# A change to a kernel

A Trainium2 kernel in Tile for eight cores. Each change is traced through the code before it is run; then its result is given, and at the end why.

## The inputs

From the reference program:

~~~python
kernel_name = 'mk_adj_resnorm_d1_adj_r2_d3861d'
~~~

The reference program's inputs, by name, type and shape, before any split over the cores:

~~~text
x: bfloat16 [32, 256, 128]
adj: bfloat16 [32, 256, 256]
L0_gnn_w_se: bfloat16 [3, 128]
L0_gnn_b_se: bfloat16 [3]
L0_gnn_conv1_w: bfloat16 [128, 128, 1]
L0_gnn_bn1_g: bfloat16 [128]
L0_gnn_bn1_b: bfloat16 [128]
L0_gnn_bn1_m: bfloat16 [128]
L0_gnn_bn1_v: bfloat16 [128]
L0_gnn_conv2_w: bfloat16 [128, 128, 17]
L0_gnn_bn2_g: bfloat16 [128]
L0_gnn_bn2_b: bfloat16 [128]
L0_gnn_bn2_m: bfloat16 [128]
L0_gnn_bn2_v: bfloat16 [128]
L0_gnn_w_msg: bfloat16 [128, 128]
L0_gnn_b_msg: bfloat16 [128]
L0_gnn_w_ih: bfloat16 [384, 256]
L0_gnn_b_ih: bfloat16 [384]
L0_gnn_w_hh: bfloat16 [384, 128]
L0_gnn_b_hh: bfloat16 [384]
~~~

## The kernel

This version passes the check below.

~~~python
import concourse.bass as bass
import concourse.tile as tile
from concourse import mybir
from concourse.libnrt import PhysicalAddress, get_dma_mask_from_physical, logical_to_physical_core_id
from concourse.masks import make_identity
ACT = mybir.ActivationFunctionType
ALU = mybir.AluOpType
AX = mybir.AxisListType
BF = mybir.dt.bfloat16
F32 = mybir.dt.float32
I32 = mybir.dt.int32
NB, N, D, TAPS = 4, 256, 128, 17
T = NB * N
EPS = 1e-5
def input_shard_spec():
    eight = ("core_a", "core_b", "hbm")
    return {"x": (eight, None, None), "adj": (eight, None, None)}
def kernel(tc, ins, outs):
    nc = tc.nc
    I = {k.replace("L0_gnn_", ""): v for k, v in ins.items()}
    out = outs[0]
    ET = mybir.EngineType
    with (
        tc.sbuf_pool(name="sb", bufs=1) as P,
        tc.tile_pool(name="ps", bufs=1, space=bass.MemoryType.PSUM) as PS,
        nc.allow_non_contiguous_dma("bias columns"),
    ):
        y = P.tile([128, NB, 2, D], BF, name="y")
        gather = [P.tile([128, 8, 2 * D], BF, name=f"gather{b}") for b in range(NB)]
        with tc.manual_schedule(engines={ET.PE, ET.Activation, ET.DVE, ET.Pool, ET.SP}):
            compute(tc, nc, I, P, PS, y, gather, out)
def compute(tc, nc, I, P, PS, y, gather, out):
    V = nc.vector
    col = lambda a: a.rearrange("(g p) -> p g", p=128)
    cb = P.tile([128, 16], BF, name="cb")
    xT = P.tile([128, T], BF, name="xT")
    nc.sync.dma_start_transpose(xT[:], I["x"].rearrange("b n d -> (b n) d"))
    wmr = P.tile([128, D], BF, name="wmr")
    nc.scalar.dma_start(out=wmr[:], in_=I["w_msg"][:, :])
    w2 = P.tile([128, D, TAPS], BF, name="w2")
    nc.scalar.dma_start(out=w2[:, 0:64, :], in_=I["conv2_w"][:, 0:64, :])
    nc.scalar.dma_start(out=cb[:, 6:7], in_=col(I["bn1_b"]))
    nc.scalar.dma_start(out=w2[:, 64:128, :], in_=I["conv2_w"][:, 64:128, :])
    ri = P.tile([128, 1], I32, name="ri")
    nc.gpsimd.iota(ri[:], [[0, 1]], base=0, channel_multiplier=1)
    rel = P.tile([128, 128], I32, name="rel")
    nc.gpsimd.iota(rel[:], [[1, 128]], base=0, channel_multiplier=-1)
    wser = P.tile([3, D], BF, name="wser")
    nc.gpsimd.dma_start(out=wser[:], in_=I["w_se"][:, :])
    nc.gpsimd.dma_start(out=cb[:, 0:1], in_=col(I["bn1_v"]))
    nc.gpsimd.dma_start(out=cb[:, 2:3], in_=col(I["bn1_g"]))
    nc.gpsimd.dma_start(out=cb[:, 4:5], in_=col(I["bn1_m"]))
    nc.gpsimd.dma_start(out=cb[:, 1:2], in_=col(I["bn2_v"]))
    w1T = P.tile([128, D], BF, name="w1T")
    nc.sync.dma_start_transpose(w1T[:], I["conv1_w"].rearrange("o i k -> o (i k)"))
    nc.sync.dma_start(out=cb[:, 5:6], in_=col(I["bn2_m"]))
    nc.sync.dma_start(out=cb[:, 7:8], in_=col(I["bn2_b"]))
    nc.sync.dma_start(out=cb[:, 3:4], in_=col(I["bn2_g"]))
    bmsg = P.tile([128, D], BF, name="bmsg")
    nc.sync.dma_start(out=bmsg[:], in_=I["b_msg"].rearrange("(r d) -> r d", r=1).broadcast_to([128, D]))
    adjT = P.tile([128, 2, NB * N], BF, name="adjT")
    nc.sync.dma_start_transpose(adjT[:], I["adj"].rearrange("b n m -> (b n) m"))
    whT = P.tile([128, 3 * D], BF, name="whT")
    nc.sync.dma_start_transpose(whT[:], I["w_hh"][:, :])
    wiT = P.tile([128, 2, 3 * D], BF, name="wiT")
    nc.sync.dma_start_transpose(wiT[:], I["w_ih"][:, :])
    warm = P.tile([128, 512], BF, name="warm")
    V.memset(warm[:], -1.0)
    ident = P.tile([128, 128], BF, name="ident")
    V.tensor_single_scalar(ident[:], rel[:], 0, op=ALU.is_equal)
    ones = P.tile([128, 128], BF, name="ones")
    nc.gpsimd.memset(ones[:], 1.0)
    mhalf = P.tile([128, 2], F32, name="mhalf")
    nc.gpsimd.memset(mhalf[:], -0.5)
    leps = P.tile([128, 1], F32, name="leps")
    nc.gpsimd.memset(leps[:], (EPS / D) ** 0.5)
    eps = P.tile([128, 1], F32, name="eps")
    nc.gpsimd.memset(eps[:], EPS)
    wa = P.tile([1, 1], F32, name="wa")
    nc.scalar.activation(wa[:], warm[0:1, 0:1], ACT.Exp)
    wp = PS.tile([128, 512], F32, name="wp", tag="c", bufs=2)
    def spin(n, cols=512):
        for _ in range(n):
            nc.tensor.matmul(wp[:, 0:cols], warm[:, 0:128], warm[:, 0:cols], start=True, stop=True)
    spin(6)
    rm = P.tile([128, 1], I32, name="rm")
    V.tensor_single_scalar(rm[:], ri[:], 31, op=ALU.bitwise_and)
    rf = P.tile([128, 1], F32, name="rf")
    V.tensor_copy(rf[:], rm[:])
    K = P.tile([128, 16], F32, name="K")
    kc = lambda i: K[:, i : i + 1]
    isS, g2, g5, g8, g11, neg, loN, cN, t1, cM, oneM, isS2 = [kc(i) for i in range(12)]
    V.tensor_single_scalar(isS, rf[:], 2.5, op=ALU.is_lt)
    V.tensor_single_scalar(g2, rf[:], 2.5, op=ALU.is_gt)
    V.tensor_single_scalar(g5, rf[:], 5.5, op=ALU.is_gt)
    V.tensor_single_scalar(g8, rf[:], 8.5, op=ALU.is_gt)
    V.tensor_single_scalar(g11, rf[:], 11.5, op=ALU.is_gt)
    V.tensor_scalar(neg, isS, 1.0, None, op0=ALU.subtract)
    V.tensor_sub(loN, g5, g8)
    V.tensor_sub(oneM, g2, g8)
    V.tensor_scalar(isS2, isS, 2.0, None, op0=ALU.mult)
    V.scalar_tensor_tensor(t1, g5, -1.0, loN, op0=ALU.mult, op1=ALU.subtract)
    V.tensor_scalar(cN, t1, 1.0, None, op0=ALU.add)
    V.scalar_tensor_tensor(t1, g11, -2.0, g8, op0=ALU.mult, op1=ALU.add)
    V.tensor_add(cM, t1, isS2)
    b1 = P.tile([128, 1], F32, name="b1")
    trs = PS.tile([128, 4], BF, name="trs", tag="t", bufs=2)
    nc.tensor.transpose(trs[:, 0:3], wser[:], ident[0:3, 0:3])
    trm = PS.tile([128, D], BF, name="trm", tag="c", bufs=2)
    nc.tensor.transpose(trm[:], wmr[:], ident[:])
    wS = P.tile([128, 11, 3], BF, name="wS")
    V.tensor_copy(wS[:], trs[:, 0:3].unsqueeze(1).broadcast_to([128, 11, 3]))
    wmT = P.tile([128, D], BF, name="wmT")
    V.tensor_copy(wmT[:], trm[:])
    wSf = wS[:].rearrange("p a c -> p (a c)")
    sp = PS.tile([128, N], F32, name="sp", tag="g", bufs=4)
    for b in range(NB):
        nc.tensor.matmul(sp[32 * b : 32 * b + 32, :], wSf[:, 0:32], xT[:, b * N : (b + 1) * N], start=True, stop=True)
    ve = P.tile([128, 2], F32, name="ve")
    rs = P.tile([128, 2], F32, name="rs")
    sc = P.tile([128, 2], F32, name="sc")
    bb = P.tile([128, 2], F32, name="bb")
    def bn_scale(i):
        k = slice(i, i + 1)
        nc.gpsimd.tensor_scalar(ve[:, k], cb[:, k], EPS, None, op0=ALU.add)
        nc.gpsimd.tensor_tensor(rs[:, k], ve[:, k], mhalf[:, k], op=ALU.pow)
        nc.gpsimd.tensor_mul(sc[:, k], cb[:, 2 + i : 3 + i], rs[:, k])
    bn_scale(0)
    nc.gpsimd.tensor_mul(b1[:], cb[:, 4:5], sc[:, 0:1])
    nc.gpsimd.tensor_sub(b1[:], cb[:, 6:7], b1[:])
    cen = P.tile([128, 128], BF, name="cen")
    V.tensor_scalar(cen[:], ident[:], -1.0 / D, None, op0=ALU.add)
    cen2 = P.tile([128, 128], BF, name="cen2")
    V.tensor_scalar(cen2[:], cen[:], 2.0, None, op0=ALU.mult)
    cenm = P.tile([128, 128], BF, name="cenm")
    V.tensor_scalar(cenm[:], cen[:], -1.0, None, op0=ALU.mult)
    msg = P.tile([128, 8, D], BF, name="msg")
    pm = []
    def message(k):
        if k % 4 == 0:
            pm.append(PS.tile([128, 4, D], F32, name="pm", tag="t", bufs=2))
        nc.tensor.matmul(pm[k // 4][:, k % 4, :], xT[:, k * 128 : (k + 1) * 128], wmT[:], start=(k % 4 == 0), stop=False, skip_group_check=True)
    for k in range(3):
        message(k)
    h = P.tile([128, NB, 2, N // 2], BF, name="h")
    hp = []
    def conv1(i):
        p = PS.tile([128, 512], F32, name="p1", tag="g", bufs=4)
        nc.tensor.matmul(p[:], w1T[:], xT[:, i * 512 : (i + 1) * 512], start=True, stop=True)
        hp.append(p)
    conv1(0)
    for k in range(3, 8):
        message(k)
    def conv1_out(i):
        nc.scalar.activation(h[:, 2 * i : 2 * i + 2].rearrange("p b c j -> p b j c"), hp[i][:].rearrange("p (b j c) -> p b j c", b=2, c=2), ACT.Relu, bias=b1[:], scale=sc[:, 0:1])
    conv1_out(0)
    sb = P.tile([128, N], BF, name="sbf")
    V.tensor_copy(sb[:], sp[:])
    u = P.tile([128, N], BF, name="u")
    V.tensor_scalar(u[:], sb[:], neg, isS, op0=ALU.mult, op1=ALU.add)
    pq = P.tile([128, N], F32, name="pq")
    V.tensor_mul(pq[:], u[:], sb[:])
    fh = P.tile([128, N], BF, name="fh")
    tn = P.tile([128, N], F32, name="tn")
    tm = P.tile([128, N], F32, name="tm")
    V.tensor_copy(fh[:], pq[:])
    nc.gpsimd.tensor_scalar(tn[:], pq[:], loN, g8, op0=ALU.mult, op1=ALU.add)
    nc.gpsimd.tensor_scalar(tm[:], pq[:], g11, oneM, op0=ALU.mult, op1=ALU.add)
    bn_scale(1)
    nc.gpsimd.tensor_mul(bb[:, 1:2], cb[:, 5:6], sc[:, 1:2])
    nc.gpsimd.tensor_sub(bb[:, 1:2], cb[:, 7:8], bb[:, 1:2])
    nc.gpsimd.dma_start(out=cb[:, 8:11], in_=col(I["b_ih"]))
    nc.gpsimd.dma_start(out=cb[:, 11:14], in_=col(I["b_hh"]))
    gb = P.tile([128, 4], F32, name="gb")
    def gate_bias():
        nc.gpsimd.tensor_add(gb[:, 0:2], cb[:, 8:10], cb[:, 11:13])
        nc.gpsimd.tensor_scalar(gb[:, 1:2], gb[:, 1:2], -1.0, None, op0=ALU.mult)
        nc.gpsimd.tensor_copy(gb[:, 2:3], cb[:, 10:11])
        nc.gpsimd.tensor_copy(gb[:, 3:4], cb[:, 13:14])
    fn = P.tile([128, N], BF, name="fn")
    fm = P.tile([128, N], BF, name="fm")
    w2T = P.tile([128, TAPS, D], BF, name="w2T")
    wP = P.tile([128, 9, D], BF, name="wP")
    wQ = P.tile([128, 9, D], BF, name="wQ")
    hs = P.tile([128, NB, N // 2], BF, name="hs")
    taps = list(range(0, TAPS, 2)) + list(range(1, TAPS, 2))
    for g, (k0, kn) in enumerate(((0, 3), (3, 3), (6, 3), (9, 4), (13, 4))):
        p = PS.tile([128, 4, D], BF, name="pw", **(dict(tag="g", bufs=4) if g < 3 else dict(tag="c", bufs=2)))
        for k in range(k0, k0 + kn):
            nc.tensor.transpose(p[:, k - k0, :], w2[:, :, taps[k]], ident[:])
        if g == 0:
            V.tensor_copy(w2T[:, k0 : k0 + kn, :], p[:, 0:kn, :])
            V.tensor_add(hs[:, 0:2], h[:, 0:2, 0, :], h[:, 0:2, 1, :])
        elif g == 2:
            V.tensor_copy(w2T[:, k0 : k0 + kn, :], p[:, 0:kn, :])
        else:
            nc.scalar.copy(w2T[:, k0 : k0 + kn, :], p[:, 0:kn, :])
    V.scalar_tensor_tensor(fn[:], fh[:], cN, tn[:], op0=ALU.mult, op1=ALU.add)
    V.tensor_sub(wP[:, 0:4, :], w2T[:, 9:13, :], w2T[:, 0:4, :])
    V.tensor_scalar(wP[:, 8, :], w2T[:, 8, :], -1.0, None, op0=ALU.mult)
    V.tensor_sub(wP[:, 4:8, :], w2T[:, 13:17, :], w2T[:, 4:8, :])
    V.scalar_tensor_tensor(fm[:], fh[:], cM, tm[:], op0=ALU.mult, op1=ALU.add)
    V.tensor_sub(wQ[:, 1:9, :], w2T[:, 9:17, :], w2T[:, 1:9, :])
    V.tensor_scalar(wQ[:, 0, :], w2T[:, 0, :], -1.0, None, op0=ALU.mult)
    xc = P.tile([128, T], BF, name="xc")
    conv_p = {0: [PS.tile([128, 2, N // 2], F32, name="pT0", tag="g", bufs=4)]}
    conv1(1)
    conv1_out(1)
    H = N // 2
    def conv2(b0, nb, part, between=None):
        bs = slice(b0, b0 + nb)
        if part == "T" and b0:
            conv_p[b0] = [PS.tile([128, nb, H], F32, name="pT", tag="c", bufs=2)]
        elif b0 == 3 or part == "P":
            pc = PS.tile([128, 2 if b0 < 3 else 1, nb, H], F32, name="p" + part, tag="c", bufs=2)
            conv_p[b0] += [pc[:, 0]] if b0 == 3 else [pc[:, 0], pc[:, 1], pc]
        if part == "T":
            dst, w, src = conv_p[b0][0][:], w2T, hs[:, bs, :]
        else:
            c = "PQ".index(part)
            dst, w, src = conv_p[b0][1 + c], (wP, wQ)[c], h[:, bs, 1 - c, :]
        for m in range(-4, 5):
            if m == 1 and between:
                between()
            lo, hi = max(0, -m), min(H, H - m)
            nc.tensor.matmul(dst[:, :, lo:hi], w[:, m + 4, :], src[:, :, lo + m : hi + m], start=(m == -4 and (b0 == 3 or part != "Q")), stop=(m == 4), skip_group_check=True)
    tx = {}
    def conv_t(b0, nb):
        t = P.tile([128, nb, H], F32, name="tsb", bufs=2)
        nc.scalar.activation(t[:], conv_p[b0][0][:], ACT.Identity, bias=bb[:, 1:2], scale=sc[:, 1:2])
        tx[b0] = P.tile([128, 2, nb, H], F32, name="tx", bufs=2)
        xv = xT[:, b0 * N : (b0 + nb) * N].rearrange("p (b j c) -> p c b j", b=nb, c=2)
        nc.gpsimd.tensor_add(tx[b0][:], xv, t[:].unsqueeze(1).broadcast_to([128, 2, nb, H]))
    def conv_out(b0, nb):
        xo = xc[:, b0 * N : (b0 + nb) * N].rearrange("p (b j c) -> p c b j", b=nb, c=2)
        a = P.tile([128, 2, nb, H], F32 if nb == 2 else BF, name=f"ca{nb}", bufs=2)
        V.scalar_tensor_tensor(a[:], conv_p[b0][3][:], sc[:, 1:2], tx[b0][:], op0=ALU.mult, op1=ALU.add)
        if nb == 2:
            nc.scalar.activation(xo, a[:], ACT.Relu)
        else:
            V.tensor_relu(xo, a[:])
    half = {}
    def conv_half(b, c):
        a = half[b, c] = P.tile([128, H], BF, name="cah", bufs=2)
        V.scalar_tensor_tensor(a[:], conv_p[b][1 + c][:, 0, :], sc[:, 1:2], tx[b][:, c, 0, :], op0=ALU.mult, op1=ALU.add)
    def half_out(b, c):
        V.tensor_relu(xc[:, b * N + c : (b + 1) * N : 2], half[b, c][:])
    def msg_bias(i):
        row = slice(64 * i, 64 * i + 1)
        nc.tensor.matmul(pm[i][:], ones[row, :], bmsg[row, :].unsqueeze(1).broadcast_to([1, 4, D]), start=False, stop=True, skip_group_check=True)
        if i == 0:
            nc.scalar.activation(msg[:, 0:4, :], pm[0][:], ACT.Relu)
        else:
            V.tensor_relu(msg[:, 4:8, :], pm[1][:])
    xn = P.tile([128, T], BF, name="xn")
    am = P.tile([128, NB, 2, N], BF, name="am")
    def dist():
        ps = []
        for b in range(NB):
            p = PS.tile([128, 2, N], F32, name="pd", tag="g", bufs=4)
            ps.append(p)
        msg_bias(0)
        msg_bias(1)
        for mc in range(2):
            for b in range(NB):
                nc.tensor.matmul(
                    ps[b][:, mc, :],
                    fm[32 * b : 32 * b + 15, mc * 128 : (mc + 1) * 128],
                    fn[32 * b : 32 * b + 15, :],
                    start=True, stop=True,
                )
        for b in range(NB):
            e = P.tile([128, 2, N], BF, name="e", bufs=4)
            nc.scalar.activation(e[:], ps[b][:], ACT.Exp)
            V.tensor_mul(am[:, b], e[:], adjT[:, :, b * N : (b + 1) * N])
    def nmp(h):
        q = PS.tile([128, 2, N], F32, name="pn", tag="t", bufs=2)
        for i in range(2):
            b = 2 * h + i
            for mc in range(2):
                nc.tensor.matmul(q[:, i, :], msg[:, 2 * b + mc, :], am[:, b, mc, :], start=(i == 0 and mc == 0), stop=(mc == 1), skip_group_check=True)
        V.tensor_copy(xn[:, h * 512 : (h + 1) * 512], q[:].rearrange("p a n -> p (a n)"))
    G = lambda g: slice(g * D, (g + 1) * D)
    def mm(p, w, r, start, stop):
        nc.tensor.matmul(p, w, r, start=start, stop=stop, skip_group_check=True)
    class Piece:
        def __init__(self, b, c=None):
            self.b, self.c, self.g = b, c, None
            self.n = N if c is None else N // 2
            self.ts = slice(b * N, (b + 1) * N) if c is None else slice(b * N + c, (b + 1) * N, 2)
    def gru_x(o):
        o.A = PS.tile([128, 2, o.n], F32, name="pA", tag="g", bufs=4)
        o.B = PS.tile([128, 2, o.n], F32, name="pB", tag="g", bufs=4)
        mm(o.A[:, 0, :], whT[:, G(0)], xT[:, o.ts], True, False)
        mm(o.A[:, 1, :], whT[:, G(2)], xT[:, o.ts], False, True)
        mm(o.B[:, 1, :], whT[:, G(1)], xT[:, o.ts], True, False)
    def gru_n(o):
        mm(o.A[:, 0, :], wiT[:, 1, G(0)], xn[:, o.ts], False, False)
        mm(o.B[:, 0, :], wiT[:, 1, G(2)], xn[:, o.ts], False, False)
        mm(o.B[:, 1, :], wiT[:, 1, G(1)], xn[:, o.ts], False, False)
    def gru_pre(o):
        gru_x(o)
        gru_n(o)
    def gru_post(*os):
        for o in os:
            mm(o.A[:, 0, :], wiT[:, 0, G(0)], xc[:, o.ts], False, True)
        for o in os:
            mm(o.B[:, 1, :], wiT[:, 0, G(1)], xc[:, o.ts], False, True)
            mm(o.B[:, 0, :], wiT[:, 0, G(2)], xc[:, o.ts], False, True)
    def gate(o):
        o.r = P.tile([128, o.n], BF, name="r", bufs=2)
        nc.scalar.activation(o.r[:], o.A[:, 0, :], ACT.Sigmoid, bias=gb[:, 0:1])
        o.z = P.tile([128, o.n], BF, name="omz", bufs=2)
        nc.scalar.activation(o.z[:], o.B[:, 1, :], ACT.Sigmoid, bias=gb[:, 1:2], scale=-1.0)
    def rest(o, pe=False):
        o.v = P.tile([128, o.n], BF if pe else F32, name="vb" if pe else "v", bufs=2)
        V.scalar_tensor_tensor(o.v[:], o.A[:, 1, :], gb[:, 3:4], o.r[:], op0=ALU.add, op1=ALU.mult)
        if not pe:
            V.tensor_add(o.v[:], o.B[:, 0, :], o.v[:])
            o.pre = o.v[:]
    def rest_pe(o):
        mm(o.B[:, 0, :], ident[:], o.v[:], False, True)
        o.pre = o.B[:, 0, :]
    def cand(o):
        o.m = P.tile([128, o.n], BF, name="n", bufs=2)
        nc.scalar.activation(o.m[:], o.pre, ACT.Tanh, bias=gb[:, 2:3])
    def early(o):
        o.w = P.tile([128, o.n], BF, name="w", bufs=2)
        V.tensor_mul(o.w[:], o.z[:], xT[:, o.ts])
    def late(o):
        o.t = P.tile([128, o.n], BF, name="tt", bufs=2)
        V.tensor_mul(o.t[:], o.z[:], o.m[:])
    def blend(o):
        bd(o)
        bt(o)
    def bd(o):
        o.d = P.tile([128, o.n], BF, name="d", bufs=2)
        V.tensor_sub(o.d[:], o.m[:], xT[:, o.ts])
    def bt(o):
        o.t = P.tile([128, o.n], BF, name="tt", bufs=2)
        V.tensor_mul(o.t[:], o.z[:], o.d[:])
    def ln_x(o):
        o.cs = range(2) if o.c is None else [o.c]
        o.q = PS.tile([128, len(o.cs), D], F32, name="py", tag="c" if o.b == 3 else "t", bufs=2)
        for i, c in enumerate(o.cs):
            nc.tensor.matmul(o.q[:, i, :], xT[:, o.b * N + c : (o.b + 1) * N : 2], cen2[:], start=(i == 0), stop=False, skip_group_check=True)
    x2 = P.tile([128, 2 * N], BF, name="x2")
    def total(o):
        o.s = P.tile([128, o.n], BF, name="s", bufs=2)
        V.tensor_add(o.s[:], x2[:, o.ts], o.t[:])
    def ln_s(o):
        o.cs = range(2)
        o.q = PS.tile([128, 2, D], F32, name="py", tag="t", bufs=2)
        for i in range(2):
            nc.tensor.matmul(o.q[:, i, :], o.s[:, i::2], cen[:], start=(i == 0), stop=True, skip_group_check=True)
    def ln_w(o):
        nk = len(o.cs)
        for i in range(nk):
            nc.tensor.matmul(o.q[:, i, :], o.w[:, i::nk], cenm[:], start=False, stop=False, skip_group_check=True)
    def ln_t(o):
        nk = len(o.cs)
        for i in range(nk):
            nc.tensor.matmul(o.q[:, i, :], o.t[:, i::nk], cen[:], start=False, stop=True, skip_group_check=True)
    def ln_sq(o, i):
        if i == 0:
            o.ss = P.tile([128, len(o.cs)], F32, name="ss", bufs=2)
        j = P.tile([128, D], BF, name="junk", bufs=2)
        nc.scalar.activation(j[:], o.q[:, i, :], ACT.Square, bias=leps[:], scale=D**-0.5, accum_out=o.ss[:, i : i + 1])
    def ln_pow(o, i=slice(0, 2)):
        if o.g is None:
            o.g = P.tile([128, 2], F32, name="gl", bufs=2)
        nc.gpsimd.tensor_tensor(o.g[:, i], o.ss[:, i], mhalf[:, i], op=ALU.pow)
    def ln_var(o):
        o.st = P.tile([128, 2, 6], F32, name="st")
        o.mv = P.tile([128, 2, 2], F32, name="mv")
        for i in range(2):
            V.bn_stats(o.st[:, i, :], o.q[:, i, :])
        for i in range(2):
            V.bn_aggr(o.mv[:, i, :], o.st[:, i, :])
        o.g = P.tile([128, 2], F32, name="sd")
        nc.scalar.activation(o.g[:], o.mv[:, :, 1], ACT.Sqrt, bias=eps[:])
    def ln_root(o):
        V.reciprocal(o.g[:], o.g[:])
        ln_out(o)
    def ln_stat(o):
        for i in range(len(o.cs)):
            ln_sq(o, i)
        ln_pow(o)
    def ln_out(o):
        V.tensor_mul(y[:, o.b], o.q[:], o.g[:].unsqueeze(2).broadcast_to([128, 2, D]))
    conv2(0, 2, "T")
    conv_t(0, 2)
    conv2(0, 2, "P")
    dist()
    nc.gpsimd.tensor_add(hs[:, 2:4], h[:, 2:4, 0, :], h[:, 2:4, 1, :])
    conv2(0, 2, "Q")
    gate_bias()
    nc.gpsimd.tensor_scalar(x2[:], xT[:, 0 : 2 * N], 2.0, None, op0=ALU.mult)
    nc.scalar.activation(wa[:], warm[0:1, 0:1], ACT.Sigmoid)
    conv_out(0, 2)
    nmp(0)
    nmp(1)
    with tc.collective(replica_groups=[list(range(8))], shared_outs=[g[:] for g in gather], sems=NB + 1) as cc:
        out_v = out.rearrange("(r b) (p c) d -> b p r (c d)", r=8, c=2)
        def arms(*engines):
            for arm in tc.SwitchCoreId(engines):
                rank = arm.logical % 8
                phys = lambda r: logical_to_physical_core_id(arm.logical - rank + r, arm.node_id_4, trn_type="TRN2")
                masks = [get_dma_mask_from_physical(phys(r), phys(0)) for r in range(1, 8)]
                yield rank, PhysicalAddress.from_phys(phys(0), node_id=arm.node_id_4), masks
        def push(b):
            for rank, root, masks in arms(mybir.EngineType.Pool):
                if rank:
                    mask = masks[rank - 1]
                    cc.remote_dma(gather[b][:, rank, :], y[:, b].rearrange("p c d -> p (c d)"), remote_sem=cc.sems[b], pid=root.pnc, routing_id=root.rid, dma_engine_mask=mask, local_sem=cc.sems[NB])
                    if b == NB - 1:
                        cc.wait_inc(cc.sems[NB], NB * bin(mask).count("1"), acquire_for_writing=[y[:]], block_collective=True)
                elif b == 0:
                    cc.wait_entry_barrier(synchronizes=[g[:] for g in gather])
        def own(b):
            for rank, root, masks in arms(mybir.EngineType.SP):
                if not rank:
                    nc.sync.dma_start(out=out_v[b, :, 0], in_=y[:, b].rearrange("p c d -> p (c d)"))
        def store(b):
            for rank, root, masks in arms(mybir.EngineType.Pool, mybir.EngineType.SP):
                if not rank:
                    cc.wait_inc(cc.sems[b], sum(bin(m).count("1") for m in masks), acquire=[gather[b][:]])
                    nc.sync.dma_start(out=out_v[b, :, 1:8], in_=gather[b][:, 1:8, :])
        o0, o1, o2, o3 = (Piece(b) for b in range(NB))
        gru_x(o0)
        gru_x(o1)
        gru_n(o0)
        gru_post(o0)
        gru_n(o1)
        gru_post(o1)
        gate(o0)
        rest(o0)
        gate(o1)
        rest(o1)
        conv2(2, 1, "T")
        conv_t(2, 1)
        conv2(2, 1, "P")
        conv2(2, 1, "Q")
        cand(o0)
        cand(o1)
        gru_x(o2)
        conv2(3, 1, "T")
        conv_t(3, 1)
        blend(o0)
        conv_out(2, 1)
        blend(o1)
        total(o0)
        gru_n(o2)
        gru_post(o2)
        gate(o2)
        rest(o2, True)
        conv2(3, 1, "P", lambda: ln_s(o0))
        ln_stat(o0)
        total(o1)
        conv2(3, 1, "Q", lambda: rest_pe(o2))
        ln_s(o1)
        cand(o2)
        ln_stat(o1)
        conv_half(3, 0)
        early(o2)
        conv_half(3, 1)
        half_out(3, 0)
        half_out(3, 1)
        gru_x(o3)
        gru_n(o3)
        ln_out(o0)
        own(0)
        push(0)
        late(o2)
        gru_post(o3)
        gate(o3)
        ln_x(o2)
        ln_w(o2)
        ln_t(o2)
        rest(o3, True)
        rest_pe(o3)
        ln_sq(o2, 0)
        ln_sq(o2, 1)
        cand(o3)
        ln_out(o1)
        own(1)
        push(1)
        ln_pow(o2)
        store(0)
        nc.scalar.activation(wa[:], eps[0:1, :], ACT.Sqrt)
        early(o3)
        late(o3)
        ln_x(o3)
        ln_w(o3)
        ln_t(o3)
        ln_out(o2)
        push(2)
        store(1)
        own(2)
        ln_var(o3)
        ln_root(o3)
        push(3)
        store(2)
        own(3)
        store(3)
~~~

## The check

Each version is built for the chip and then run in the instruction-level simulator with its race detector on. The run must end, and the outputs must be finite and agree with the reference within bounds. A version can fail by a data race, a semaphore race, a deadlock, NaN or inf, wrong values, a read of memory that it has not written, or a refusal by the build. The simulator fills memory that was never written with NaN and refuses most reads of bytes that still belong to an earlier tile. Tile gives a tile its slot at its first write; tiles of one tag take their slots in the order in which the code first writes them, while other ready work may be reordered; a deadlock over slots is found when the kernel is built.

## Change 1, to the kernel above

~~~diff
--- before.py
+++ after.py
@@ -43,13 +43,13 @@
     nc.scalar.dma_start(out=w2[:, 64:128, :], in_=I["conv2_w"][:, 64:128, :])
     ri = P.tile([128, 1], I32, name="ri")
     nc.gpsimd.iota(ri[:], [[0, 1]], base=0, channel_multiplier=1)
+    wser = P.tile([3, D], BF, name="wser")
+    nc.gpsimd.dma_start(out=cb[:, 0:1], in_=col(I["bn1_v"]))
+    nc.gpsimd.dma_start(out=wser[:], in_=I["w_se"][:, :])
+    nc.gpsimd.dma_start(out=cb[:, 2:3], in_=col(I["bn1_g"]))
+    nc.gpsimd.dma_start(out=cb[:, 4:5], in_=col(I["bn1_m"]))
     rel = P.tile([128, 128], I32, name="rel")
     nc.gpsimd.iota(rel[:], [[1, 128]], base=0, channel_multiplier=-1)
-    wser = P.tile([3, D], BF, name="wser")
-    nc.gpsimd.dma_start(out=wser[:], in_=I["w_se"][:, :])
-    nc.gpsimd.dma_start(out=cb[:, 0:1], in_=col(I["bn1_v"]))
-    nc.gpsimd.dma_start(out=cb[:, 2:3], in_=col(I["bn1_g"]))
-    nc.gpsimd.dma_start(out=cb[:, 4:5], in_=col(I["bn1_m"]))
     nc.gpsimd.dma_start(out=cb[:, 1:2], in_=col(I["bn2_v"]))
     w1T = P.tile([128, D], BF, name="w1T")
     nc.sync.dma_start_transpose(w1T[:], I["conv1_w"].rearrange("o i k -> o (i k)"))
@@ -66,8 +66,6 @@
     nc.sync.dma_start_transpose(wiT[:], I["w_ih"][:, :])
     warm = P.tile([128, 512], BF, name="warm")
     V.memset(warm[:], -1.0)
-    ident = P.tile([128, 128], BF, name="ident")
-    V.tensor_single_scalar(ident[:], rel[:], 0, op=ALU.is_equal)
     ones = P.tile([128, 128], BF, name="ones")
     nc.gpsimd.memset(ones[:], 1.0)
     mhalf = P.tile([128, 2], F32, name="mhalf")
@@ -103,19 +101,13 @@
     V.tensor_scalar(cN, t1, 1.0, None, op0=ALU.add)
     V.scalar_tensor_tensor(t1, g11, -2.0, g8, op0=ALU.mult, op1=ALU.add)
     V.tensor_add(cM, t1, isS2)
+    ident = P.tile([128, 128], BF, name="ident")
+    V.tensor_single_scalar(ident[:], rel[:], 0, op=ALU.is_equal)
     b1 = P.tile([128, 1], F32, name="b1")
-    trs = PS.tile([128, 4], BF, name="trs", tag="t", bufs=2)
-    nc.tensor.transpose(trs[:, 0:3], wser[:], ident[0:3, 0:3])
     trm = PS.tile([128, D], BF, name="trm", tag="c", bufs=2)
     nc.tensor.transpose(trm[:], wmr[:], ident[:])
-    wS = P.tile([128, 11, 3], BF, name="wS")
-    V.tensor_copy(wS[:], trs[:, 0:3].unsqueeze(1).broadcast_to([128, 11, 3]))
     wmT = P.tile([128, D], BF, name="wmT")
     V.tensor_copy(wmT[:], trm[:])
-    wSf = wS[:].rearrange("p a c -> p (a c)")
-    sp = PS.tile([128, N], F32, name="sp", tag="g", bufs=4)
-    for b in range(NB):
-        nc.tensor.matmul(sp[32 * b : 32 * b + 32, :], wSf[:, 0:32], xT[:, b * N : (b + 1) * N], start=True, stop=True)
     ve = P.tile([128, 2], F32, name="ve")
     rs = P.tile([128, 2], F32, name="rs")
     sc = P.tile([128, 2], F32, name="sc")
@@ -148,8 +140,18 @@
         p = PS.tile([128, 512], F32, name="p1", tag="g", bufs=4)
         nc.tensor.matmul(p[:], w1T[:], xT[:, i * 512 : (i + 1) * 512], start=True, stop=True)
         hp.append(p)
+    sp = PS.tile([128, N], F32, name="sp", tag="g", bufs=4)
     conv1(0)
-    for k in range(3, 8):
+    for k in range(3, 6):
+        message(k)
+    trs = PS.tile([128, 4], BF, name="trs", tag="c", bufs=2)
+    nc.tensor.transpose(trs[:, 0:3], wser[:], ident[0:3, 0:3])
+    wS = P.tile([128, 11, 3], BF, name="wS")
+    V.tensor_copy(wS[:], trs[:, 0:3].unsqueeze(1).broadcast_to([128, 11, 3]))
+    wSf = wS[:].rearrange("p a c -> p (a c)")
+    for b in range(NB):
+        nc.tensor.matmul(sp[32 * b : 32 * b + 32, :], wSf[:, 0:32], xT[:, b * N : (b + 1) * N], start=True, stop=True)
+    for k in range(6, 8):
         message(k)
     def conv1_out(i):
         nc.scalar.activation(h[:, 2 * i : 2 * i + 2].rearrange("p b c j -> p b j c"), hp[i][:].rearrange("p (b j c) -> p b j c", b=2, c=2), ACT.Relu, bias=b1[:], scale=sc[:, 0:1])
@@ -159,18 +161,12 @@
     u = P.tile([128, N], BF, name="u")
     V.tensor_scalar(u[:], sb[:], neg, isS, op0=ALU.mult, op1=ALU.add)
     pq = P.tile([128, N], F32, name="pq")
-    V.tensor_mul(pq[:], u[:], sb[:])
     fh = P.tile([128, N], BF, name="fh")
     tn = P.tile([128, N], F32, name="tn")
     tm = P.tile([128, N], F32, name="tm")
-    V.tensor_copy(fh[:], pq[:])
-    nc.gpsimd.tensor_scalar(tn[:], pq[:], loN, g8, op0=ALU.mult, op1=ALU.add)
-    nc.gpsimd.tensor_scalar(tm[:], pq[:], g11, oneM, op0=ALU.mult, op1=ALU.add)
     bn_scale(1)
     nc.gpsimd.tensor_mul(bb[:, 1:2], cb[:, 5:6], sc[:, 1:2])
     nc.gpsimd.tensor_sub(bb[:, 1:2], cb[:, 7:8], bb[:, 1:2])
-    nc.gpsimd.dma_start(out=cb[:, 8:11], in_=col(I["b_ih"]))
-    nc.gpsimd.dma_start(out=cb[:, 11:14], in_=col(I["b_hh"]))
     gb = P.tile([128, 4], F32, name="gb")
     def gate_bias():
         nc.gpsimd.tensor_add(gb[:, 0:2], cb[:, 8:10], cb[:, 11:13])
@@ -195,12 +191,18 @@
             V.tensor_copy(w2T[:, k0 : k0 + kn, :], p[:, 0:kn, :])
         else:
             nc.scalar.copy(w2T[:, k0 : k0 + kn, :], p[:, 0:kn, :])
-    V.scalar_tensor_tensor(fn[:], fh[:], cN, tn[:], op0=ALU.mult, op1=ALU.add)
+    V.tensor_mul(pq[:], u[:], sb[:])
+    V.tensor_copy(fh[:], pq[:])
+    nc.gpsimd.tensor_scalar(tn[:], pq[:], loN, g8, op0=ALU.mult, op1=ALU.add)
+    nc.gpsimd.tensor_scalar(tm[:], pq[:], g11, oneM, op0=ALU.mult, op1=ALU.add)
     V.tensor_sub(wP[:, 0:4, :], w2T[:, 9:13, :], w2T[:, 0:4, :])
     V.tensor_scalar(wP[:, 8, :], w2T[:, 8, :], -1.0, None, op0=ALU.mult)
     V.tensor_sub(wP[:, 4:8, :], w2T[:, 13:17, :], w2T[:, 4:8, :])
+    V.scalar_tensor_tensor(fn[:], fh[:], cN, tn[:], op0=ALU.mult, op1=ALU.add)
     V.scalar_tensor_tensor(fm[:], fh[:], cM, tm[:], op0=ALU.mult, op1=ALU.add)
     V.tensor_sub(wQ[:, 1:9, :], w2T[:, 9:17, :], w2T[:, 1:9, :])
+    nc.gpsimd.dma_start(out=cb[:, 8:11], in_=col(I["b_ih"]))
+    nc.gpsimd.dma_start(out=cb[:, 11:14], in_=col(I["b_hh"]))
     V.tensor_scalar(wQ[:, 0, :], w2T[:, 0, :], -1.0, None, op0=ALU.mult)
     xc = P.tile([128, T], BF, name="xc")
     conv_p = {0: [PS.tile([128, 2, N // 2], F32, name="pT0", tag="g", bufs=4)]}
~~~

### Trace

1. Hunks, in order.
- Pool head: `rel` iota moves behind three DMAs; `bn1_v` now precedes `wser`.
- `ident` leaves its place after `warm`.
- `ident` returns after `cM`; the `trs`/`wS`/`sp` block goes.
- `sp` tile() (tag g) stands before `conv1(0)`; messages split 3..5 and 6..7; between them `trs` (now tag c, was t), `wS`, four `sp` matmuls.
- `pq`, `fh`, `tn`, `tm` and the `b_ih`/`b_hh` DMAs leave.
- They return after the `pw` loop; `fn` moves after the `wP` ops.

2. Pool head. `rel` [128,128] I32 is still written by the iota, before its only reader, `ident`. The DMAs fill `wser` and cb columns 0, 2, 4, whose readers are the `trs` transpose and `bn_scale(0)`/`b1`, all later. The three columns are disjoint, so swapping issue order changes no value.

3. Is `ident` read before its new line? The lines between are `spin(6)`, which uses `warm`, and the K column operations on `rf`. First reader is `nc.tensor.transpose(trm[:], wmr[:], ident[:])`, just after. `cen` follows on DVE. The write precedes every read by name.

4. Tag c, two slots. First writes: `wp`, `trm`, `trs`, `pw` g=3, `pw` g=4, then `pP` and the rest. `trs` takes the slot of `wp`, whose last access is the sixth spin matmul. `pw` g=3 takes `trm`'s, freed by the `wmT` copy; g=4 takes `trs`'s, freed by the `wS` copy. Both copies stand on DVE before any PE work they could depend on through this slot. `pP` needs `pw` g=3 gone: its reader is `nc.scalar.copy`, earlier on ACT. One extra early tile shifts parity only; the later c tiles keep their own order and releases.

5. Tag t loses `trs`: `pm0` and `pm1` take both slots unopposed; `pn` of `nmp(0)` needs `pm0` read, which `msg_bias(0)` does inside `dist()`, earlier. `pn` of `nmp(1)` needs `msg_bias(1)`, also inside `dist()`. Totals stay c 2 + t 2 + g 4 = 8 banks.

6. Tag g, four slots, slot given at first write rather than at tile(). First writes are now `p1`(0), `sp`, `pw0`, `pw1`, `pw2`, `p1`(1), `pT0`, `pd` x4. Could `pw2` wait for ever on `p1`(0)? Its release is `conv1_out(0)` on ACT, which needs `sc` and `b1` from Pool; Pool's path there (cb DMAs, `mhalf`) waits on no PE result after `conv1(0)`. `p1`(1) can take the slot of `sp`, read by `V.tensor_copy(sb[:], sp[:])`, ahead of the loop's DVE copies. `pT0` takes `pw0`, read by DVE at g=0. `pd` then take `pw1`, `pw2`, `p1`(1), `pT0`: readers ACT copy, DVE copy, `conv1_out(1)`, `conv_t`, all written before `dist()`. No circle closes.

7. Accumulation bits: does the `trs` transpose or a `sp` matmul disturb the open `pm1` group between k=5 and k=6? The Trainium skill's PSUM page limits a first matmul's clear to its own bank. `trs` is in c, `sp` in g, `pm1` in t: separate banks. The four `sp` outputs start at partitions 0, 32, 64, 96, separate quadrants, filling all 128 partitions that `sb` reads. The transpose writes three bf16 columns of `trs`; per that page the odd last one is paired with a zero in column 3, which `trs[:, 0:3]` never reads.

8. DVE and PE order together: DVE runs `ident`, `wmT`, `cen`, `cen2`, `cenm`, `wS`, `sb`. PE runs `trm`, messages 0..2, `conv1(0)`, 3..5, `trs`, `sp`. DVE at `wS` waits on `trs`; PE's earlier messages need only `wmT` and `xT`, and `sp` needs `wS`. Each wait points backward.

9. Moved maths. `pq` reads `u` and `sb`, both earlier; `fh` then `tn`, `tm` on Pool read `pq` and K columns, all SBUF. `fn` reads `fh`, `tn`, `cN`; `fm` reads `fh`, `tm`, `cM`: all written above. DVE stops at `fn` for Pool's `tn`, and Pool has `pq` already. First use of `fm`/`fn` is `dist()`.

10. The late cb 8:14 DMAs: is `gate_bias()` still behind them? It is called after `conv2(0, 2, "Q")`, well below, and reads 8:14 after both writes. Earlier readers touch columns 0..7 only, so no overlap arises. Tile supplies the semaphore waits.

11. Weighing: every moved read follows its writer and each slot's release precedes its next taker. The riskiest new access is `trs` in a c slot, closed by the `wS` copy that precedes `pw` g=4. A pass is expected.

Verdict before the run: it passes the check (chance of passing: 93 in 100).

### Result

The version passed the check.

## Why change 1 passed

A near version deadlocked:

~~~text
concourse.bass_interp.DeadlockException: Deadlock detected!
Tile trs_210 (needed by I-211, InstMatmult from kernel.py::147) is waiting for a slot of tag 't' of pool 'ps' (bufs=2); all of that tag's slots are held by pm_199, pm_207.
If the tiles on a line above must be live at the same time, raise bufs= for their tag or give some of them another tag.
Core 0, ins I-213, InstTensorCopy from kernel.py::149 deadlocked waiting for instruction I-211, InstMatmult from kernel.py::147 to complete in instruction I-213
Core 0, ins I-215, InstMatmult from kernel.py::153 deadlocked waiting for instruction I-213, InstTensorCopy from kernel.py::149 to complete in instruction I-215
[cut]
~~~

From that version to this one:

~~~diff
--- before.py
+++ after.py
@@ -141,13 +141,13 @@
         nc.tensor.matmul(p[:], w1T[:], xT[:, i * 512 : (i + 1) * 512], start=True, stop=True)
         hp.append(p)
+    sp = PS.tile([128, N], F32, name="sp", tag="g", bufs=4)
     conv1(0)
     for k in range(3, 6):
         message(k)
-    trs = PS.tile([128, 4], BF, name="trs", tag="t", bufs=2)
+    trs = PS.tile([128, 4], BF, name="trs", tag="c", bufs=2)
     nc.tensor.transpose(trs[:, 0:3], wser[:], ident[0:3, 0:3])
     wS = P.tile([128, 11, 3], BF, name="wS")
     V.tensor_copy(wS[:], trs[:, 0:3].unsqueeze(1).broadcast_to([128, 11, 3]))
     wSf = wS[:].rearrange("p a c -> p (a c)")
-    sp = PS.tile([128, N], F32, name="sp", tag="g", bufs=4)
     for b in range(NB):
         nc.tensor.matmul(sp[32 * b : 32 * b + 32, :], wSf[:, 0:32], xT[:, b * N : (b + 1) * N], start=True, stop=True)
~~~

The weak place is the slot of `trs`, now first written after `message(5)`, when `message(0)` and `message(4)` have opened both `pm` tiles of tag `t` (bufs=2). They are released only after `msg_bias(0)` and `msg_bias(1)` inside `dist()`.

The near version kept `trs` on tag `t`. Its message says `trs_210` waits for a slot of `t` while `pm_199` and `pm_207` hold both; the copy I-213 (`wS`) and the matmul I-215 (likely the first `sp` one) wait behind it. The reads that release them, the Relu activation of `pm[0]` and the `V.tensor_relu` of `pm[1]`, need the `msg_bias` matmuls, which come later in the Tensor queue than the `trs` transpose, so the wait has no end.

Here `tag="c"` gives `trs` a slot of `c`: `wp` was last touched by `spin(6)` and `trm` is read by `V.tensor_copy(wmT[:], trm[:])`, and neither depends on `trs`. `wS` then frees it before `pw` takes it. The other difference, the earlier `sp` tile() call, gives no slot: Tile gives one at first write, and `conv1(0)` still writes first.

In the kernel before the change, `trs` was on `t` safely, since it was written and read by `wS` before any `pm`.

The rule, a tile waits until a slot of its tag is free, comes from the message.

On a chip. No chip run of this version is shown, and a pass in the simulator leaves that open.

The trace in hindsight. The decision rested on step 4, which gives `trs` the `c` slot of `wp` and frees it with the `wS` copy; step 5 leaves both `t` slots to `pm0` and `pm1`, without spelling out that a third tile there would wait for ever. Step 1 is false in "behind three DMAs": four now stand before the `rel` iota, `cb[:, 0:1]`, `wser`, `cb[:, 2:3]` and `cb[:, 4:5]`; step 2 lists all four destinations, so nothing turned on it. Step 3's list of the lines between is incomplete: the memsets of `ones`, `mhalf`, `leps` and `eps`, the `wa` activation, the `rm` operation and the copy of `rm` into `rf` also stand there, and none of them reads `ident`, so its conclusion holds. The slot chains in steps 4 to 6 and the 8-bank total recount correctly. The run settles the slot-cycle question of step 6 for the build and simulator. No step rested on left-out lines.

To carry over. When a PSUM tile's first write moves later, list which tiles of its tag are open at the new point and where each is last read or written; if all slots are held by tiles released only after work that `manual_schedule` queues behind it, the build deadlocks.
